# A change to a kernel

A Trainium2 kernel in Tile. Each change is traced through the code before it is run; then its result is given, and at the end why.

## The inputs

From the reference program:

~~~python
kernel_name = 'mk_rec_standalone_d1_rec_eca47e'
def setup_inputs(seed: int = 0):
    np.random.seed(seed)
    _w = jnp.asarray
    def _rec_inputs():
        import jax
        import jax.numpy as jnp
        _rk = jax.random.key(seed)
        r_x = -0.000520686 + 1.00062 * jax.random.normal(jax.random.fold_in(_rk, 1), (4096, 32, 16), jnp.float32)
        return r_x
    r_x = _rec_inputs()
    def _L0_rec_setup():
        import jax, jax.numpy as jnp
        import numpy as np
        EPS = 1e-05
        ROWS, FIELDS, EMB = (4096, 32, 16)
        def _batchnorm(h, gamma, beta):
            mean = jnp.mean(h, axis=(0, 2), keepdims=True)
            var = jnp.var(h, axis=(0, 2), keepdims=True)
            return (h - mean) * jax.lax.rsqrt(var + EPS) * gamma[None, :, None] + beta[None, :, None]
        def _cin_layer(out, x, W, b, gamma, beta):
            r, _, e = x.shape
            h = jnp.einsum('rne,rfe->rnfe', out, x).reshape(r, -1, e)
            h = jnp.einsum('rce,oc->roe', h, W) + b[None, :, None]
            return _batchnorm(h, gamma, beta)
        key = jax.random.key(seed)
        k = jax.random.split(key, 5)
        x = jax.random.normal(k[0], (ROWS, FIELDS, EMB), dtype=jnp.float32)
        W1 = jax.random.normal(k[1], (128, 1024), dtype=jnp.float32) * (1.0 / np.sqrt(1024))
        b1 = jax.random.normal(k[2], (128,), dtype=jnp.float32) * 0.01
        W2 = jax.random.normal(k[3], (128, 2048), dtype=jnp.float32) * (1.0 / np.sqrt(2048))
        b2 = jax.random.normal(k[4], (128,), dtype=jnp.float32) * 0.01
        g1 = jnp.ones((128,), jnp.float32)
        beta1 = jnp.zeros((128,), jnp.float32)
        g2 = jnp.ones((128,), jnp.float32)
        beta2 = jnp.zeros((128,), jnp.float32)
        return {'x': x, 'W1': W1, 'b1': b1, 'g1': g1, 'beta1': beta1, 'W2': W2, 'b2': b2, 'g2': g2, 'beta2': beta2}
    _L0_rec_all = _L0_rec_setup()
    _L0_rec_in = {k: v for k, v in _L0_rec_all.items() if k in ('W1', 'b1', 'g1', 'beta1', 'W2', 'b2', 'g2', 'beta2', )}
    del _L0_rec_all
    return {
        "r_x": r_x,
        "L0_rec_W1": _L0_rec_in["W1"],
        "L0_rec_b1": _L0_rec_in["b1"],
        "L0_rec_g1": _L0_rec_in["g1"],
        "L0_rec_beta1": _L0_rec_in["beta1"],
        "L0_rec_W2": _L0_rec_in["W2"],
        "L0_rec_b2": _L0_rec_in["b2"],
        "L0_rec_g2": _L0_rec_in["g2"],
        "L0_rec_beta2": _L0_rec_in["beta2"],
    }
~~~

## The kernel

This version passes the check below.

~~~python
from contextlib import ExitStack
import concourse.bass as bass
import concourse.tile as tile
from concourse import mybir
from concourse._compat import with_exitstack
FP = mybir.dt.float32
BF = mybir.dt.bfloat16
AF = mybir.ActivationFunctionType
ALU = mybir.AluOpType
AX = mybir.AxisListType
P = 128
ROWS, FIELDS, EMB = 4096, 32, 16
SITES = ROWS * EMB
T = 1024
NT = SITES // T
BLK = 512
KEEP = 64
EPS = 1e-5
OFF_A, OFF_B, OFF_D = (1, 1), (0, 5), (18, -3)
XROWS = 50
SB = 8
PARTS = [(0, 3), (48, 3), (96, 2)]
FIRST1, LAST1 = [512, 512], [512, 256, 256]
START, MID = 11, (20, 6)
FIRST2, LAST2 = [256, 256, 512], [512, 256, 256]
def fields(off):
    return [
        (off[0] + (2 * gh + gl) * off[1] + i) % FIELDS
        for gh in range(2) for i in range(FIELDS) for gl in range(2)
    ]
def pairs():
    a, b, d = (fields(o) for o in (OFF_A, OFF_B, OFF_D))
    c = b[64:] + b[:64]
    return [list(zip(*xy)) for xy in ((a, b), (a, d), (c, d), (b, d))]
SQUARES = next(m for m, c in enumerate(pairs()) if any(n == f for n, f in c))
def segments(first, last):
    found = []
    for t in range(NT):
        c = 0
        for w in first if t == 0 else last if t == NT - 1 else [T]:
            found.append((t, c, w))
            c += w
    return found
def blocks(w):
    return [slice(k, min(k + BLK, w)) for k in range(0, w, BLK)]
@with_exitstack
def tile_cin(ctx: ExitStack, tc: tile.TileContext, x, w1, w2, wl, bn, sel, out):
    nc = tc.nc
    const = ctx.enter_context(tc.tile_pool(name="const", bufs=1))
    dram = ctx.enter_context(tc.tile_pool(name="dram", bufs=1, space=bass.MemoryType.DRAM))
    psum = ctx.enter_context(tc.tile_pool(name="psum", bufs=4, space=bass.MemoryType.PSUM))
    xpool = ctx.enter_context(tc.tile_pool(name="xpool", bufs=4))
    rpool = ctx.enter_context(tc.tile_pool(name="rpool", bufs=9))
    ppool = ctx.enter_context(tc.tile_pool(name="ppool", bufs=2))
    qpool = ctx.enter_context(tc.tile_pool(name="qpool", bufs=4))
    zpool = ctx.enter_context(tc.tile_pool(name="zpool", bufs=5))
    ctx.enter_context(tc.manual_schedule())
    def ctile(name, shape, dtype=FP):
        return const.tile(shape, dtype, tag=name, name=name)
    def xat(t, row, col, dims):
        return bass.AP(x.tensor, x.offset + (t * XROWS + row) * T + col, dims)
    w1_sb = ctile("w1", [P, 4, P])
    w1m_sb = ctile("w1m", [P, 4, P])
    small = ctile("small", [P, 10 + SB])
    w2_sb = ctile("w2", [P, 16, P])
    sel_sb = ctile("sel", [KEEP, P + 8])
    wl1_sb = ctile("wl1", [P, P], BF)
    zeros = ctile("zeros", [P, BLK], BF)
    wl2_sb = ctile("wl2", [P, SB, P], BF)
    d1 = const.tile([P, ROWS // 2], FP, tag="d", name="d1")
    columns = [small[:, k : k + 1] for k in range(10 + SB)]
    (b1, g1, beta1, b2, g2, beta2, unequal), part, mine = columns[:7], columns[7:10], columns[10:]
    def pair_weights(m):
        if m == SQUARES:
            nc.vector.scalar_tensor_tensor(
                w1_sb[:, m, :], w1m_sb[:, m, :], unequal, w1_sb[:, m, :], ALU.mult, ALU.add
            )
        else:
            nc.vector.tensor_tensor(w1_sb[:, m, :], w1_sb[:, m, :], w1m_sb[:, m, :], ALU.add)
    def split(value, first, second, third, rest):
        nc.scalar.copy(first, value)
        yield
        nc.vector.tensor_tensor(rest, value, first, ALU.subtract)
        nc.scalar.copy(second, rest)
        yield
        nc.vector.tensor_tensor(third, rest, second, ALU.subtract)
    def leftover_weights():
        wl_sb = rpool.tile([P, T], FP, tag="r", name="wl")[:, : 4 * P].rearrange("p (a b c) -> p a b c", a=2, b=2)
        nc.gpsimd.dma_start(wl_sb, wl)
        yield
        w = rpool.tile([P, T], FP, tag="r", name="wlw")[:, : 2 * P].rearrange("p (a c) -> p a c", a=2)
        rest = rpool.tile([P, T], FP, tag="r", name="wlr")[:, : 2 * P].rearrange("p (a c) -> p a c", a=2)
        p = ppool.tile([P, 3, T], BF, tag="p3", name="wlp")[:, :, : 2 * P].rearrange("p k (a c) -> p k a c", a=2)
        nc.vector.tensor_tensor(w, wl_sb[:, :, 0, :], wl_sb[:, :, 1, :], ALU.add)
        yield from split(w, p[:, 0], p[:, 1], p[:, 2], rest)
        nc.vector.tensor_scalar(wl1_sb, p[:, 0, 0], part[0], None, ALU.mult)
        for k in (1, 2):
            nc.vector.scalar_tensor_tensor(wl1_sb, p[:, k, 0], part[k], wl1_sb, ALU.mult, ALU.add)
        for g in range(SB):
            if g == 2:
                yield
            nc.vector.tensor_scalar(wl2_sb[:, g, :], p[:, 2, 1], mine[g], None, ALU.mult)
        yield
    def keep_warm(n):
        ps = psum.tile([P, T], FP, tag="ps", name="warm")
        for _ in range(n):
            nc.tensor.matmul(ps[:, :BLK], zeros[:, :P], zeros, start=True, stop=True)
    count = {}
    def statistics(ps, w, stats):
        for b in blocks(w):
            n = count.get(id(stats), 0)
            nc.vector.bn_stats(stats[:, n, :], ps[:, b])
            count[id(stats)] = n + 1
    def sums(d, row, h):
        w = h.shape[1]
        nc.vector.tensor_reduce(
            d[:, row : row + w // EMB], h.rearrange("p (r e) -> p r e", e=EMB), AX.X, ALU.add
        )
    def batchnorm(stats, bias, gamma, beta, l):
        mv, ve, sd, r, rg, c, mean = (
            ctile(f"{n}{l}", [P, 2 if n == "mv" else 1]) for n in ("mv", "ve", "sd", "r", "rg", "c", "mean")
        )
        ss = ctile(f"ss{l}", [P, 3])
        nc.vector.bn_aggr(mv, stats.rearrange("p a b -> p (a b)"))
        nc.vector.tensor_scalar(ve, mv[:, 1:2], EPS, None, ALU.add)
        nc.scalar.activation(sd, ve, AF.Sqrt)
        nc.vector.tensor_scalar(mean, mv[:, 0:1], bias, -1.0, ALU.add, ALU.mult)
        nc.vector.reciprocal(r, sd)
        nc.vector.tensor_scalar(c, r, r, ve, ALU.mult, ALU.mult)
        nc.vector.tensor_scalar(rg, r, gamma, None, ALU.mult)
        nc.vector.tensor_scalar(c, c, -0.5, 1.5, ALU.mult, ALU.add)
        nc.vector.tensor_tensor(ss[:, 0:1], rg, c, ALU.mult)
        nc.vector.scalar_tensor_tensor(ss[:, 1:2], mean, ss[:, 0:1], beta, ALU.mult, ALU.add)
        return ss
    h = [dram.tile([KEEP, T], FP, tag=f"h{t}", name=f"h{t}") for t in range(NT)]
    segs = segments(FIRST1, LAST1)
    N = len(segs)
    stats1 = const.tile([P, sum(len(blocks(w)) for *_, w in segs), 6], FP, tag="stats", name="stats1")
    xs, zs, pss, ls, ps3, qs, ds = {}, {}, {}, {}, {}, {}, {}
    def load1(s):
        t, c0, w = segs[s]
        xt = xs[s] = xpool.tile([P, 4, T], FP, tag="x", name="xt")
        for k, off in ((2, OFF_B), (0, OFF_A), (3, OFF_D)):
            for gh in range(2):
                nc.sync.dma_start(
                    xt[KEEP * gh : KEEP * (gh + 1), k, :w],
                    xat(t, off[0] + 2 * gh * off[1], c0, [[T, FIELDS], [off[1] * T, 2], [1, w]]),
                )
    def load_leftover(t, c0, w):
        ls[t, c0] = [rpool.tile([P, T], FP, tag="r", name="l") for _ in range(2)]
        for k, l in enumerate(ls[t, c0]):
            nc.sync.dma_start(l[:, :w], xat(t, 16 * k, c0, [[XROWS * T, SB], [T, 16], [1, w]]))
    def leftover(t, c0, w):
        if t not in ps3:
            ps3[t] = ppool.tile([P, 3, T], BF, tag="p3", name="p3")
        p3 = ps3[t][:, :, c0 : c0 + w]
        l, m = (one[:, :w] for one in ls.pop((t, c0)))
        nc.vector.tensor_tensor(l, l, m, ALU.mult)
        yield from split(l, p3[:, 0], p3[:, 1], p3[:, 2], m)
    def spread(s, queue=nc.sync):
        t, c0, w = segs[s]
        q = qs[s] = qpool.tile([P, T], BF, tag="q", name="q")
        g = 16 * (t % SB)
        for k, (row, copies) in enumerate(PARTS):
            src = ps3[t - t % SB][g : g + 16, k, c0 : c0 + w]
            queue.dma_start(
                q[row : row + 16 * copies, :w], src.unsqueeze(1).to_broadcast([16, copies, w])
            )
    def turn(s):
        xt, w = xs[s], segs[s][2]
        nc.scalar.copy(xt[:KEEP, 1, :w], xt[KEEP:, 2, :w])
        nc.scalar.copy(xt[KEEP:, 1, :w], xt[:KEEP, 2, :w])
    def products1(s):
        xt, w = xs.pop(s), segs[s][2]
        zs[s] = []
        for u, (one, two) in enumerate(((0, slice(2, 4)), (3, slice(1, 3)))):
            z = zpool.tile([P, 2, T], FP, tag="z", name="z")
            if s == 0:
                for k in range(2):
                    pair_weights(2 * u + k)
                    nc.vector.tensor_tensor(z[:, k, :w], xt[:, one, :w], xt[:, two, :w][:, k, :], ALU.mult)
            else:
                nc.vector.tensor_tensor(
                    z[:, :, :w], xt[:, one, :w].unsqueeze(1).to_broadcast([P, 2, w]), xt[:, two, :w], ALU.mult
                )
            zs[s] += [z[:, 0, :], z[:, 1, :]]
    def matmul1(s):
        ps = pss[s] = psum.tile([P, T], FP, tag="ps", name="ps")
        for b in blocks(segs[s][2]):
            for m, z in enumerate(zs[s]):
                nc.tensor.matmul(ps[:, b], w1_sb[:, m, :], z[:, b], start=(m == 0), stop=False)
        del zs[s]
    def matmul1_leftover(s):
        t, c0, w = segs[s]
        ps, q, p3 = pss[s], qs.pop(s), ps3[t - t % SB][:, 2, c0 : c0 + w]
        for b in blocks(w):
            nc.tensor.matmul(ps[:, b], wl1_sb, q[:, b], start=False, stop=False)
            nc.tensor.matmul(ps[:, b], wl2_sb[:, t % SB, :], p3[:, b], start=False, stop=True)
    def finish1(s):
        t, c0, w = segs[s]
        ps = pss.pop(s)
        statistics(ps, w, stats1)
        kt = rpool.tile([P, T], FP, tag="r", name="kt")
        nc.scalar.activation(kt[:KEEP, :w], ps[:KEEP, :w], AF.Identity, bias=b1[:KEEP])
        nc.gpsimd.dma_start(h[t][:, c0 : c0 + w], kt[:KEEP, :w])
        half, odd = t // 2, t % 2
        if not odd and c0 == 0:
            ds[half] = rpool.tile([P, T], FP, tag="r", name="dt")
        nc.scalar.activation(
            ds[half][KEEP * odd : KEEP * (odd + 1), c0 : c0 + w], ps[KEEP:, :w], AF.Identity, bias=b1[KEEP:]
        )
    def sums1(s):
        t, c0, w = segs[s]
        if t % 2 and c0 + w == T:
            sums(d1, t // 2 * (T // EMB), ds.pop(t // 2))
    segs2 = segments(FIRST2, LAST2)
    N2 = len(segs2)
    bs, rs = {}, {}
    def load2(s):
        t, c0, w = segs2[s]
        bs[s] = xpool.tile([P, 4, T], FP, tag="x", name="b")
        nc.sync.dma_start(bs[s][:, :, :w], xat(t, 0, c0, [[0, 16], [T, FIELDS], [1, w]]))
        for i in range(4):
            r = rs[s, i] = rpool.tile([P, T], FP, tag="r", name="r")
            src = h[t][16 * i : 16 * (i + 1), c0 : c0 + w]
            nc.sync.dma_start(r[:, :w], src.unsqueeze(1).to_broadcast([16, 8, w]))
    one = ctile("one", [P, 1])
    nc.vector.memset(one, 1.0)
    nc.vector.memset(zeros, 0.0)
    nc.scalar.activation(one, one, AF.Sqrt)
    nc.gpsimd.dma_start(w1_sb[:, 0, :], w1[0, :, 0, :])
    nc.gpsimd.dma_start(w1m_sb[:, 0, :], w1[1, :, 0, :])
    nc.gpsimd.dma_start(w1_sb[:, 1:, :], w1[0, :, 1:, :])
    nc.gpsimd.dma_start(w1m_sb[:, 1:, :], w1[1, :, 1:, :])
    nc.gpsimd.dma_start(small, bn)
    weights = leftover_weights()
    next(weights)
    lead = len(FIRST1) + 2
    parts = [leftover(*segs[s]) for s in range(len(FIRST1))]
    for s in range(3):
        load1(s)
    for s in range(len(FIRST1)):
        load_leftover(*segs[s])
    load1(3)
    keep_warm(START)
    for s in range(lead):
        turn(s)
        products1(s)
        matmul1(s)
        if s < 2:
            next(weights)
            if s == 1:
                next(weights)
        if s >= 2:
            next(parts[0], None)
            next(parts[1], None)
    for p in parts:
        next(p, None)
    for s in range(lead, lead + 2):
        load1(s)
    for s in range(lead):
        spread(s, nc.gpsimd if s % 2 else nc.sync)
    load1(lead + 2)
    load_leftover(SB, 0, T)
    spread(lead)
    spread(lead + 1)
    turn(lead)
    products1(lead)
    next(weights, None)
    turn(lead + 1)
    for s in range(lead):
        matmul1_leftover(s)
        finish1(s)
        sums1(s)
    parts = leftover(SB, 0, T)
    for s in range(lead, N):
        t, c0, w = segs[s]
        if s + 3 < N:
            load1(s + 3)
        if t % SB == 0 and t + SB < NT:
            load_leftover(t + SB, 0, T)
            parts = leftover(t + SB, 0, T)
        if s + 2 < N:
            spread(s + 2)
        if 12 <= t < 20:
            m = 2 * (t - 12)
            nc.sync.dma_start(w2_sb[:, m : m + 2, :], w2[:, m : m + 2, :])
        if t == 20:
            nc.sync.dma_start(sel_sb, sel)
        if s == N - 2:
            load2(0)
        if s + 2 < N:
            turn(s + 2)
        if s + 1 < N:
            products1(s + 1)
        if t == 4 or t % SB in (1, 3, 5):
            next(parts, None)
        matmul1(s)
        matmul1_leftover(s)
        if s > lead:
            finish1(s - 1)
            sums1(s - 1)
    finish1(N - 1)
    keep_warm(MID[0])
    ss1 = batchnorm(stats1, b1, g1, beta1, 1)
    ssm = ctile("ssm", [KEEP, 4, 2])
    nc.vector.tensor_tensor(
        ssm,
        ss1[:KEEP, 0:2].unsqueeze(1).to_broadcast([KEEP, 4, 2]),
        sel_sb[:, P:].rearrange("p (i k) -> p i k", k=2),
        ALU.mult,
    )
    ps_ss = psum.tile([P, T], FP, tag="ps", name="ps_ss")
    nc.tensor.matmul(ps_ss[:, :8], sel_sb[:, :P], ssm.rearrange("p i k -> p (i k)"), start=True, stop=True)
    keep_warm(MID[1])
    ssa = ctile("ssa", [P, 4, 2])
    nc.vector.tensor_copy(ssa.rearrange("p i k -> p (i k)"), ps_ss[:, :8])
    def normalize(s, i):
        r, w = rs[s, i], segs2[s][2]
        nc.scalar.activation(r[:, :w], r[:, :w], AF.Identity, scale=ssa[:, i, 0:1], bias=ssa[:, i, 1:2])
    def unit2(s, i, g):
        w = segs2[s][2]
        ps, r, b = pss[s], rs[s, i], bs[s]
        z = zpool.tile([P, 2, T], FP, tag="z", name="z")
        nc.vector.tensor_tensor(
            z[:, :, :w], r[:, :w].unsqueeze(1).to_broadcast([P, 2, w]), b[:, 2 * g : 2 * g + 2, :w], ALU.mult
        )
        for j in range(2):
            m = 4 * i + 2 * g + j
            for k in blocks(w):
                nc.tensor.matmul(ps[:, k], w2_sb[:, m, :], z[:, j, k], start=(m == 0), stop=(m == 15))
    def sums2(s):
        t, c0, w = segs2[s]
        sums(d2, (t * T + c0) // EMB, pss.pop(s)[:, :w])
    for i in range(4):
        normalize(0, i)
    for s in range(N2):
        pss[s] = psum.tile([P, T], FP, tag="ps", name="ps")
        if s + 1 < N2:
            load2(s + 1)
        for i in range(4):
            for g in range(2):
                unit2(s, i, g)
            if s + 1 < N2:
                normalize(s + 1, i)
            if i == 1 and s >= 1:
                if s == 1:
                    d2 = const.tile([P, ROWS], FP, tag="d2", name="d2")
                    stats2 = const.tile(
                        [P, sum(len(blocks(w)) for *_, w in segs2), 6], FP, tag="stats", name="stats2"
                    )
                statistics(pss[s - 1], segs2[s - 1][2], stats2)
                sums2(s - 1)
            if s == 0 and i == 0:
                sums1(N - 1)
                direct = ctile("direct", [P, 2])
                for odd in range(2):
                    to = slice(KEEP * odd, KEEP * (odd + 1))
                    nc.vector.tensor_copy(direct[to, 0:1], ss1[KEEP:, 0:1])
                    nc.vector.tensor_scalar(direct[to, 1:2], ss1[KEEP:, 1:2], float(EMB), None, ALU.mult)
                nc.gpsimd.tensor_scalar(d1, d1, direct[:, 0:1], direct[:, 1:2], ALU.mult, ALU.add)
                for odd in range(2):
                    nc.gpsimd.dma_start(
                        out[:KEEP].rearrange("p (t o r) -> p t o r", o=2, r=T // EMB)[:, :, odd, :],
                        d1[KEEP * odd : KEEP * (odd + 1)].rearrange("p (t r) -> p t r", r=T // EMB),
                    )
    statistics(pss[N2 - 1], segs2[-1][2], stats2)
    ss2 = batchnorm(stats2, b2, g2, beta2, 2)
    sums2(N2 - 1)
    bs2 = ctile("bs2", [P, 1])
    nc.vector.scalar_tensor_tensor(bs2, b2, ss2[:, 0:1], ss2[:, 1:2], ALU.mult, ALU.add)
    nc.vector.tensor_scalar(ss2[:, 2:3], bs2, float(EMB), None, ALU.mult)
    c = 0
    for q, n in enumerate((256, 768, 1024, 1024, 1024)):
        o = d2[:, c : c + n]
        nc.vector.tensor_scalar(o, o, ss2[:, 0:1], ss2[:, 2:3], ALU.mult, ALU.add)
        (nc.sync if q % 2 == 0 else nc.scalar).dma_start(out[KEEP:, c : c + n], o)
        c += n
def kernel(**inputs):
    import numpy as np
    import concourse.bacc as bacc
    from concourse.bass_utils import run_bass_kernel_spmd
    x = np.asarray(inputs["r_x"])
    w1 = np.asarray(inputs["L0_rec_W1"])
    w2 = np.asarray(inputs["L0_rec_W2"])
    xt = x.reshape(NT, T // EMB, FIELDS, EMB).transpose(0, 2, 1, 3).reshape(NT, FIELDS, T)
    xt = np.concatenate([xt, xt[:, : XROWS - FIELDS]], axis=1)
    w1nf = w1.reshape(P, FIELDS, FIELDS).transpose(1, 2, 0)
    idx = np.array(pairs()).transpose(2, 1, 0)
    w1t = np.stack([w1nf[idx[0], idx[1]], w1nf[idx[1], idx[0]]])
    p = np.arange(P)
    i1 = np.concatenate([np.repeat(np.arange(16), copies) for _, copies in PARTS])
    k1 = np.concatenate([np.tile(np.arange(copies), 16) for _, copies in PARTS])
    wlt = np.stack([np.stack([w1nf[i, i + 16], w1nf[i + 16, i]], axis=1) for i in (i1, p % 16)], axis=1)
    w2t = np.ascontiguousarray(w2.reshape(P, 4, 16, 8, 4).transpose(2, 3, 1, 4, 0)).reshape(P, 16, P)
    rows = np.zeros((P, 4 + SB), np.float32)
    rows[:, 0] = [n != f for n, f in pairs()[SQUARES]]
    rows[p, 1 + k1] = 1.0
    rows[p, 4 + p // 16] = 1.0
    bn = np.stack(
        [np.asarray(inputs[f"L0_rec_{k}"]) for k in ("b1", "g1", "beta1", "b2", "g2", "beta2")], axis=1
    )
    bn = np.concatenate([bn, rows], axis=1)
    n = np.arange(KEEP)
    sel = np.zeros((KEEP, P + 8), np.float32)
    sel[:, :P] = n[:, None] % 16 == p // 8
    sel[:, P:] = n[:, None] // 16 == np.arange(8) // 2
    nc = bacc.Bacc("TRN2", target_bir_lowering=False, num_devices=1)
    arrays, args = {}, []
    for name, a in (("x", xt), ("w1", w1t), ("w2", w2t), ("wl", wlt), ("bn", bn), ("sel", sel)):
        a = np.ascontiguousarray(a)
        arrays[f"in_{name}"] = a
        args.append(
            nc.dram_tensor(f"in_{name}", a.shape, mybir.dt.from_np(a.dtype), kind="ExternalInput").ap()
        )
    out = nc.dram_tensor("out", (KEEP + P, ROWS), FP, kind="ExternalOutput").ap()
    with tile.TileContext(nc) as tc:
        tile_cin(tc, *args, out)
    r = run_bass_kernel_spmd(nc, [arrays], core_ids=[0])
    return np.ascontiguousarray(r.results[0]["out"].T)
~~~

## The check

Each version is built for the chip and then run in the instruction-level simulator with its race detector on. The run must end, and the outputs must be finite and agree with the reference within bounds. A version can fail by a data race, a semaphore race, a deadlock, NaN or inf, wrong values, a read of memory that it has not written, or a refusal by the build. The simulator fills memory that was never written with NaN and refuses most reads of bytes that still belong to an earlier tile. Tile gives a tile its slot at its first write; tiles of one tag take their slots in the order in which the code first writes them, while other ready work may be reordered; a deadlock over slots is found when the kernel is built.

## Change 1, to the kernel above

~~~diff
--- before.py
+++ after.py
@@ -22,7 +22,7 @@
 PARTS = [(0, 3), (48, 3), (96, 2)]
 FIRST1, LAST1 = [512, 512], [512, 256, 256]
 START, MID = 11, (20, 6)
-FIRST2, LAST2 = [256, 256, 512], [512, 256, 256]
+FIRST2, LAST2 = [256, 768], [512, 256, 256]
 def fields(off):
     return [
         (off[0] + (2 * gh + gl) * off[1] + i) % FIELDS
@@ -49,18 +49,18 @@
     const = ctx.enter_context(tc.tile_pool(name="const", bufs=1))
     dram = ctx.enter_context(tc.tile_pool(name="dram", bufs=1, space=bass.MemoryType.DRAM))
     psum = ctx.enter_context(tc.tile_pool(name="psum", bufs=4, space=bass.MemoryType.PSUM))
-    xpool = ctx.enter_context(tc.tile_pool(name="xpool", bufs=4))
-    rpool = ctx.enter_context(tc.tile_pool(name="rpool", bufs=9))
+    xpool = ctx.enter_context(tc.tile_pool(name="xpool", bufs=5))
+    rpool = ctx.enter_context(tc.tile_pool(name="rpool", bufs=8))
     ppool = ctx.enter_context(tc.tile_pool(name="ppool", bufs=2))
     qpool = ctx.enter_context(tc.tile_pool(name="qpool", bufs=4))
-    zpool = ctx.enter_context(tc.tile_pool(name="zpool", bufs=5))
+    zpool = ctx.enter_context(tc.tile_pool(name="zpool", bufs=4))
     ctx.enter_context(tc.manual_schedule())
     def ctile(name, shape, dtype=FP):
         return const.tile(shape, dtype, tag=name, name=name)
     def xat(t, row, col, dims):
         return bass.AP(x.tensor, x.offset + (t * XROWS + row) * T + col, dims)
-    w1_sb = ctile("w1", [P, 4, P])
-    w1m_sb = ctile("w1m", [P, 4, P])
+    w1_both = ctile("w1", [P, 2, 4, P])
+    w1_sb, w1m_sb = w1_both[:, 0], w1_both[:, 1]
     small = ctile("small", [P, 10 + SB])
     w2_sb = ctile("w2", [P, 16, P])
     sel_sb = ctile("sel", [KEEP, P + 8])
@@ -116,20 +116,24 @@
         nc.vector.tensor_reduce(
             d[:, row : row + w // EMB], h.rearrange("p (r e) -> p r e", e=EMB), AX.X, ALU.add
         )
-    def batchnorm(stats, bias, gamma, beta, l):
+    def batchnorm(stats, bias, gamma, beta, l, summed=False):
         mv, ve, sd, r, rg, c, mean = (
             ctile(f"{n}{l}", [P, 2 if n == "mv" else 1]) for n in ("mv", "ve", "sd", "r", "rg", "c", "mean")
         )
-        ss = ctile(f"ss{l}", [P, 3])
+        ss = ctile(f"ss{l}", [P, 2])
         nc.vector.bn_aggr(mv, stats.rearrange("p a b -> p (a b)"))
         nc.vector.tensor_scalar(ve, mv[:, 1:2], EPS, None, ALU.add)
         nc.scalar.activation(sd, ve, AF.Sqrt)
         nc.vector.tensor_scalar(mean, mv[:, 0:1], bias, -1.0, ALU.add, ALU.mult)
+        if summed:
+            nc.vector.tensor_scalar(mean, mean, bias, float(EMB), ALU.add, ALU.mult)
+            sumbeta = ctile("sumbeta", [P, 1])
+            nc.vector.tensor_scalar(sumbeta, beta, float(EMB), None, ALU.mult)
+            beta = sumbeta
         nc.vector.reciprocal(r, sd)
         nc.vector.tensor_scalar(c, r, r, ve, ALU.mult, ALU.mult)
-        nc.vector.tensor_scalar(rg, r, gamma, None, ALU.mult)
-        nc.vector.tensor_scalar(c, c, -0.5, 1.5, ALU.mult, ALU.add)
-        nc.vector.tensor_tensor(ss[:, 0:1], rg, c, ALU.mult)
+        nc.vector.tensor_scalar(rg, r, gamma, -0.5, ALU.mult, ALU.mult)
+        nc.vector.scalar_tensor_tensor(ss[:, 0:1], c, -3.0, rg, ALU.add, ALU.mult)
         nc.vector.scalar_tensor_tensor(ss[:, 1:2], mean, ss[:, 0:1], beta, ALU.mult, ALU.add)
         return ss
     h = [dram.tile([KEEP, T], FP, tag=f"h{t}", name=f"h{t}") for t in range(NT)]
@@ -202,7 +206,7 @@
         statistics(ps, w, stats1)
         kt = rpool.tile([P, T], FP, tag="r", name="kt")
         nc.scalar.activation(kt[:KEEP, :w], ps[:KEEP, :w], AF.Identity, bias=b1[:KEEP])
-        nc.gpsimd.dma_start(h[t][:, c0 : c0 + w], kt[:KEEP, :w])
+        nc.sync.dma_start(h[t][:, c0 : c0 + w], kt[:KEEP, :w])
         half, odd = t // 2, t % 2
         if not odd and c0 == 0:
             ds[half] = rpool.tile([P, T], FP, tag="r", name="dt")
@@ -220,18 +224,20 @@
         t, c0, w = segs2[s]
         bs[s] = xpool.tile([P, 4, T], FP, tag="x", name="b")
         nc.sync.dma_start(bs[s][:, :, :w], xat(t, 0, c0, [[0, 16], [T, FIELDS], [1, w]]))
-        for i in range(4):
-            r = rs[s, i] = rpool.tile([P, T], FP, tag="r", name="r")
-            src = h[t][16 * i : 16 * (i + 1), c0 : c0 + w]
-            nc.sync.dma_start(r[:, :w], src.unsqueeze(1).to_broadcast([16, 8, w]))
+        r = rs[s] = xpool.tile([P, 4, T], FP, tag="x", name="r")
+        src = h[t].rearrange("(n i) c -> n i c", i=4)
+        if w == T:
+            src = src.rearrange("n i c -> n (i c)").unsqueeze(1).to_broadcast([16, 8, 4 * T])
+            nc.sync.dma_start(r.rearrange("p i c -> p (i c)"), src)
+        else:
+            for i in range(4):
+                nc.sync.dma_start(r[:, i, :w], src[:, i, c0 : c0 + w].unsqueeze(1).to_broadcast([16, 8, w]))
     one = ctile("one", [P, 1])
     nc.vector.memset(one, 1.0)
     nc.vector.memset(zeros, 0.0)
     nc.scalar.activation(one, one, AF.Sqrt)
-    nc.gpsimd.dma_start(w1_sb[:, 0, :], w1[0, :, 0, :])
-    nc.gpsimd.dma_start(w1m_sb[:, 0, :], w1[1, :, 0, :])
-    nc.gpsimd.dma_start(w1_sb[:, 1:, :], w1[0, :, 1:, :])
-    nc.gpsimd.dma_start(w1m_sb[:, 1:, :], w1[1, :, 1:, :])
+    nc.gpsimd.dma_start(w1_both[:, :, 0, :], w1[:, :, 0, :])
+    nc.gpsimd.dma_start(w1_both[:, :, 1:, :], w1[:, :, 1:, :])
     nc.gpsimd.dma_start(small, bn)
     weights = leftover_weights()
     next(weights)
@@ -316,11 +322,11 @@
     ssa = ctile("ssa", [P, 4, 2])
     nc.vector.tensor_copy(ssa.rearrange("p i k -> p (i k)"), ps_ss[:, :8])
     def normalize(s, i):
-        r, w = rs[s, i], segs2[s][2]
+        r, w = rs[s][:, i], segs2[s][2]
         nc.scalar.activation(r[:, :w], r[:, :w], AF.Identity, scale=ssa[:, i, 0:1], bias=ssa[:, i, 1:2])
     def unit2(s, i, g):
         w = segs2[s][2]
-        ps, r, b = pss[s], rs[s, i], bs[s]
+        ps, r, b = pss[s], rs[s][:, i], bs[s]
         z = zpool.tile([P, 2, T], FP, tag="z", name="z")
         nc.vector.tensor_tensor(
             z[:, :, :w], r[:, :w].unsqueeze(1).to_broadcast([P, 2, w]), b[:, 2 * g : 2 * g + 2, :w], ALU.mult
@@ -365,15 +371,12 @@
                         d1[KEEP * odd : KEEP * (odd + 1)].rearrange("p (t r) -> p t r", r=T // EMB),
                     )
     statistics(pss[N2 - 1], segs2[-1][2], stats2)
-    ss2 = batchnorm(stats2, b2, g2, beta2, 2)
+    ss2 = batchnorm(stats2, b2, g2, beta2, 2, summed=True)
     sums2(N2 - 1)
-    bs2 = ctile("bs2", [P, 1])
-    nc.vector.scalar_tensor_tensor(bs2, b2, ss2[:, 0:1], ss2[:, 1:2], ALU.mult, ALU.add)
-    nc.vector.tensor_scalar(ss2[:, 2:3], bs2, float(EMB), None, ALU.mult)
     c = 0
     for q, n in enumerate((256, 768, 1024, 1024, 1024)):
         o = d2[:, c : c + n]
-        nc.vector.tensor_scalar(o, o, ss2[:, 0:1], ss2[:, 2:3], ALU.mult, ALU.add)
+        nc.vector.tensor_scalar(o, o, ss2[:, 0:1], ss2[:, 1:2], ALU.mult, ALU.add)
         (nc.sync if q % 2 == 0 else nc.scalar).dma_start(out[KEEP:, c : c + n], o)
         c += n
 def kernel(**inputs):
@@ -387,7 +390,7 @@
     xt = np.concatenate([xt, xt[:, : XROWS - FIELDS]], axis=1)
     w1nf = w1.reshape(P, FIELDS, FIELDS).transpose(1, 2, 0)
     idx = np.array(pairs()).transpose(2, 1, 0)
-    w1t = np.stack([w1nf[idx[0], idx[1]], w1nf[idx[1], idx[0]]])
+    w1t = np.stack([w1nf[idx[0], idx[1]], w1nf[idx[1], idx[0]]], axis=1)
     p = np.arange(P)
     i1 = np.concatenate([np.repeat(np.arange(16), copies) for _, copies in PARTS])
     k1 = np.concatenate([np.tile(np.arange(copies), 16) for _, copies in PARTS])
@@ -402,9 +405,12 @@
     )
     bn = np.concatenate([bn, rows], axis=1)
     n = np.arange(KEEP)
+    order = np.concatenate([n % 4 * 16 + n // 4, np.arange(KEEP, P)])
+    w1t, wlt = w1t[..., order], wlt[..., order]
+    bn[:, :3] = bn[order, :3]
     sel = np.zeros((KEEP, P + 8), np.float32)
-    sel[:, :P] = n[:, None] % 16 == p // 8
-    sel[:, P:] = n[:, None] // 16 == np.arange(8) // 2
+    sel[:, :P] = n[:, None] // 4 == p // 8
+    sel[:, P:] = n[:, None] % 4 == np.arange(8) // 2
     nc = bacc.Bacc("TRN2", target_bir_lowering=False, num_devices=1)
     arrays, args = {}, []
     for name, a in (("x", xt), ("w1", w1t), ("w2", w2t), ("wl", wlt), ("bn", bn), ("sel", sel)):
~~~

### Trace

1. Hunks, in order.
 - `FIRST2` becomes `[256, 768]`, which changes the segments of layer 2.
 - Pools: xpool 4→5, rpool 9→8, zpool 5→4.
 - `w1` and `w1m` become one tile `w1_both` [P,2,4,P] with two views.
 - `batchnorm`: new `summed` path, tile `sumbeta`, `ss` of 2 columns, refolded factor.
 - `finish1`: the write of h moves from gpsimd to sync.
 - `load2`: one `r` tile [P,4,T] under tag "x" replaces four under tag "r". h rows are regrouped as `(n i)`.
 - The w1 loads are merged into two. `normalize` and `unit2` index `rs[s][:, i]`.
 - Tail: `bs2` and `ss2[:, 2:3]` are gone.
 - Host: `w1t` stacked on axis 1, `order` applied to w1t, wlt and `bn[:, :3]`, new `sel`.

2. Space, in bytes per partition. Pools: x 5×16384 = 81920, r 8×4096 = 32768, p3 2×6144 = 12288, q 4×2048 = 8192, z 4×8192 = 32768, together 167936. Constants padded to 32: w1 4096, small 96, w2 8192, sel 544, wl1 256, zeros 1024, wl2 2048, d1 8192, stats 130×24 = 3120→3136, d2 16384, `one` 32, two batchnorms of 8 tiles 512, ssm, ssa, direct and sumbeta 128. That is 44640. The total is 212576, against 208 KiB = 212992, the usable size the Trainium skill's SBUF page gives approximately. It fits with only a few hundred bytes left, a thin margin. PSUM stays 4×2 banks = 8.

3. Can layer 1 starve on z with four slots? `products1(s + 1)` takes two z tiles before `matmul1(s)`. At s=4: z of 4 and z of 5, four live. At s=5, `products1(6)` reuses the slots of 4, whose readers `matmul1(4)` stand earlier in the code. The prologue does `matmul1(s)` straight after each `products1(s)`, and `products1(lead)` adds two. At s=N-2 the count is again four. Layer 2 consumes each z in the same `unit2`. Four is exactly enough.

4. Tag "r" with eight slots. First writes: wl, four l tiles, then wlw and wlr at s=0, seven in all. The weights finish with w and rest at s=1, in the second `next(weights)`. Both `parts` finish before `load_leftover(SB, 0, T)`, so its two tiles take slot 8 and a freed one. `finish1(0..3)` adds kt, dt(0), kt, kt, kt, dt(1), with dt(0) released by `sums1(2)`. In a middle trip, t=8, two l tiles live until t=13, one or two dt, and kt in passing: at most about six. The last dt is read by `sums1(N - 1)` in layer 2, where nothing takes an r slot now. Each release precedes its next claim.

5. Tag "x" with five slots. The start loads 0..3, four live; the main loop holds s+1, s+2, s+3. At s=N-2 only x of N-1 remains and `load2(0)` adds b and r: three. In layer 2 segment s holds two and `load2(s + 1)` two more: four. `load2(2)` at s=1 takes the fifth slot or those of segment 0, whose `unit2` calls are already written. No slot wait points forward in the code.

6. Does the h write on sync block something it needs? It waits for kt, hence for ps of that segment, which needs `load1` and `spread` issued earlier and products and matmuls written earlier. Each of these stands before the h write in the code. `load2(0)` reads h[0], written thousands of instructions before. Same-queue order would not order the DRAM write and read, as the skill's DMA page says; the tracked accesses to the tile `h[t]` supply the completion wait. No cycle and no race.

7. Load of r. For w=T: h[t] as [16,4,1024], i stepping one row of 1024, so `n (i c)` merges to 4096 contiguous elements; broadcast [16,8,4096] equals 128×4096. For w=256, 512 and 768: `src[:, i, c0 : c0 + w]` gives [16,w], broadcast to [16,8,w] for `r[:, i, :w]`. `normalize` and `unit2` read only `:w` of every i, all four written. The destination's leading dimension is the partition, so the skill's rule about later partition steps is kept.

8. Segment (0,256,768): blocks 0:512 and 512:768, one bank each. Stats blocks 1+2+124+3 = 130, as sized. `sums2` writes columns 16..63. `xat` columns 256..1023 stay inside the row.

9. Channel order. PSUM partition q<64 holds channel (q%4)·16 + q//4, since both weights and b1, g1, beta1 are permuted alike. r at partition p, index i, takes row q = 4(p//8)+i, thus channel 16i + p//8, exactly the old tile i, matching the unchanged `w2t`. Example p=9, i=2: q=6, channel 2·16+1 = 33; old: 32+1 = 33. `sel`: q//4 == p//8 and q%4 == i select the same q. Channels 64..127 keep their order for `direct`. The mask columns of bn from 6 on are not permuted, rightly, as they follow input partitions.

10. w1: idx is (2,128,4), each gather (128,4,128), stack on axis 1 gives (128,2,4,128). Both DMA slices match, [128,2,128] and [128,2,3,128], and cover all four m of both halves before `pair_weights`.

11. Batchnorm. rg = -0.5·r·gamma; (c-3)·rg = r·gamma·(1.5-0.5c), as before. Layer 2: mean = -(m+b), then (mean+b)·16 = -16m; shift = -16m·scale + 16·beta. The old value was 16(b·scale - (m+b)·scale + beta), equal. `sumbeta` is written before its read. `summed` is false for layer 1, where the bias is already in h. Column 2 of ss has no reader left. The operands are SBUF vectors and immediates, legal on VectorE, and the in-place mean is ordered by generated waits.

12. Weighing: slots, order, shapes and algebra all close. The riskiest access is the `r` tile under tag "x" read through the regrouped h; `order` with the new `sel` closes its values and five slots close its allocation. The residual risk is the thin margin. The forecast is that the version passes.

Verdict before the run: it passes the check (chance of passing: 87 in 100).

### Result

The version passed the check.

## Why change 1 passed

A near version deadlocked:

~~~text
DeadlockException: Deadlock detected!
Tile wlw_230 (needed by I-233, InstTensorTensor from kernel.py::94) is waiting for a slot of tag 'r' of pool 'rpool' (bufs=5); all of that tag's slots are held by l_186, l_187, l_190, l_191, wl_163.
If the tiles on a line above must be live at the same time, raise bufs= for their tag or give some of them another tag.
  line 425, in kernel: with tile.TileContext(nc) as tc:
~~~

From that version to this one:

~~~diff
--- before.py
+++ after.py
@@ -51,8 +51,8 @@
     psum = ctx.enter_context(tc.tile_pool(name="psum", bufs=4, space=bass.MemoryType.PSUM))
     xpool = ctx.enter_context(tc.tile_pool(name="xpool", bufs=5))
-    rpool = ctx.enter_context(tc.tile_pool(name="rpool", bufs=5))
+    rpool = ctx.enter_context(tc.tile_pool(name="rpool", bufs=8))
     ppool = ctx.enter_context(tc.tile_pool(name="ppool", bufs=2))
     qpool = ctx.enter_context(tc.tile_pool(name="qpool", bufs=4))
-    zpool = ctx.enter_context(tc.tile_pool(name="zpool", bufs=5))
+    zpool = ctx.enter_context(tc.tile_pool(name="zpool", bufs=4))
     ctx.enter_context(tc.manual_schedule())
     def ctile(name, shape, dtype=FP):
@@ -60,6 +60,6 @@
     def xat(t, row, col, dims):
         return bass.AP(x.tensor, x.offset + (t * XROWS + row) * T + col, dims)
-    w1_sb = ctile("w1", [P, 4, P])
-    w1m_sb = ctile("w1m", [P, 4, P])
+    w1_both = ctile("w1", [P, 2, 4, P])
+    w1_sb, w1m_sb = w1_both[:, 0], w1_both[:, 1]
     small = ctile("small", [P, 10 + SB])
     w2_sb = ctile("w2", [P, 16, P])
@@ -237,8 +237,6 @@
     nc.vector.memset(zeros, 0.0)
     nc.scalar.activation(one, one, AF.Sqrt)
-    nc.gpsimd.dma_start(w1_sb[:, 0, :], w1[0, :, 0, :])
-    nc.gpsimd.dma_start(w1m_sb[:, 0, :], w1[1, :, 0, :])
-    nc.gpsimd.dma_start(w1_sb[:, 1:, :], w1[0, :, 1:, :])
-    nc.gpsimd.dma_start(w1m_sb[:, 1:, :], w1[1, :, 1:, :])
+    nc.gpsimd.dma_start(w1_both[:, :, 0, :], w1[:, :, 0, :])
+    nc.gpsimd.dma_start(w1_both[:, :, 1:, :], w1[:, :, 1:, :])
     nc.gpsimd.dma_start(small, bn)
     weights = leftover_weights()
@@ -393,5 +391,5 @@
     w1nf = w1.reshape(P, FIELDS, FIELDS).transpose(1, 2, 0)
     idx = np.array(pairs()).transpose(2, 1, 0)
-    w1t = np.stack([w1nf[idx[0], idx[1]], w1nf[idx[1], idx[0]]])
+    w1t = np.stack([w1nf[idx[0], idx[1]], w1nf[idx[1], idx[0]]], axis=1)
     p = np.arange(P)
     i1 = np.concatenate([np.repeat(np.arange(16), copies) for _, copies in PARTS])
~~~

Tag "r" could most easily have broken. `next(weights)` before the loop writes `wl_sb`, and two `load_leftover` calls write four `l` tiles, so five are live at s=0. The next `next(weights)` writes `w` from `wl_sb`: the source is still being read, so a sixth slot is required. The `l` tiles cannot free one, because `leftover` first runs at `s >= 2`.

The near version had `bufs=5`. Its message names exactly these holders, `l_186, l_187, l_190, l_191, wl_163`, with `wlw_230` waiting. The waiting `InstTensorTensor` is itself the reader that would let `wl` go. The rule, from the message and the code, is that under `manual_schedule` a first write cannot wait for a slot whose last reader is that instruction or a later one on the same engine.

`bufs=8` removes the block. `rest` is first written at s=1, after the last read of `wl_sb`, so the start peaks at six live tiles. The kernel before the change had nine.

The z pool pays for the space. Eight r and four z slots total 212576 bytes; with five z slots the total would be 220768, above 212992. Four z slots suffice, since `products1(s + 1)` comes just before `matmul1(s)` and each segment uses two. The w1 merge is unrelated to the deadlock.

The trace in hindsight. The forecast was right. Step 4 decided it, by following tag "r" through the start.

Step 4 is false in "wlw and wlr at s=0, seven in all": `split` yields before it writes `rest`, so wlr is first written at s=1. Seven tiles are claimed in all over the start, but at most six are live. Also false there is "two l tiles live until t=13": the product tile is last read at t=11, and only the second lasts to t=13. Neither changes the finding.

The byte total 212576, the 130 blocks and the channel mapping recount correctly. The pass settles the doubt over the thin margin for the build. A run on a chip: not run.

To carry over. When a change lowers the `bufs` of a shared tag, count live tiles at each first write, with a generator's yields placed in their real trip. Include the source that the writing instruction still reads.
